# A change to a kernel

A Trainium2 kernel in raw Bass. Each change is traced through the code before it is run; then its result is given, and at the end why.

## The inputs

From the reference program:

~~~python
kernel_name = 'mk_adj_preln_d1_adj_r2_5029d9'
~~~

The reference program's inputs, by name, type and shape:

~~~text
x: float32 [2048, 256]
adj: int32 [2048, 2048]
nodemask: int32 [2048]
L0_gnn_h_target: float32 [2048, 256]
L0_gnn_ln1_scale: float32 [256]
L0_gnn_ln1_bias: float32 [256]
L0_gnn_Wq: float32 [256, 256]
L0_gnn_bq: float32 [256]
L0_gnn_Wk: float32 [256, 256]
L0_gnn_bk: float32 [256]
L0_gnn_Wv: float32 [256, 256]
L0_gnn_bv: float32 [256]
L0_gnn_Wo: float32 [256, 256]
L0_gnn_bo: float32 [256]
L0_gnn_ln2_scale: float32 [256]
L0_gnn_ln2_bias: float32 [256]
L0_gnn_W1: float32 [256, 1024]
L0_gnn_W2: float32 [1024, 256]
~~~

## The kernel

This version passes the check below. Parts that the changes do not touch are left out, as marked.

~~~python
from contextlib import ExitStack
import concourse.bass as bass
from concourse import mybir
F32 = mybir.dt.float32
F16 = mybir.dt.float16
BF16 = mybir.dt.bfloat16
I32 = mybir.dt.int32
ALU = mybir.AluOpType
ACT = mybir.ActivationFunctionType
P = 128
N = 2048
D = 256
H = 8
HD = D // H
F = 4 * D
NT = N // P
DC = D // P
FC = F // P
TB = 512
TT = TB // P
NTB = N // TB
HALF = N // 2
UNITS = NTB * H
STEPS = NT
PAIRS = 2 * TT
TILES = UNITS * STEPS
# ... lines 27 to 29 left out
RAMP = PAIRS
ROWS = 3 * HD
SHIFT_ROW = ROWS
# ... lines 33 to 37 left out
SHIFT_MAX = 65504.0
MEAN_W = 2.0 ** -11
# ... lines 40 to 66 stand in the diff
        return "qp", k + 1, QP_AT[r, s]
    if k > 0 and (r, s) in CT_AT:
        return "cT", k - 1, CT_AT[r, s]
    if k > 0 and (r, s) in WO_AT:
# ... lines 71 to 83 stand in the diff
def early_pair(e):
    return e // PAIRS, e % TT, e % PAIRS // TT
def pairs_at(u, j):
    if u == 0:
        first = RAMP + (2 * j if j < 6 else j + 6)
# ... lines 89 to 104 stand in the diff
    return i % 2, 1 + (k - 1) * TT + i // 2 + 1
def masks_dve(k, i):
    return PAIRS * k + i + 1
def gnn_kernel(nc, x, adj, nodemask, h_target, ln1_scale, ln1_bias, Wq, bq, Wk, bk, Wv, bv, Wo, bo,
               ln2_scale, ln2_bias, W1, W2, out):
    with ExitStack() as top:
# ... lines 111 to 114 left out
        def sem(name):
            return top.enter_context(nc.semaphore(name))
# ... lines 117 to 129 left out
        q_stage = sb("q_stage", [P, 2, DC, TB], F16)
# ... lines 131 to 140 left out
        shift = sb("shift", [P, TT, SHIFT_ROW + 1], F16)
# ... lines 142 to 161 left out
        LN1_G, LN1_B, BK, BQ, BO, BV, LN2_G, LN2_B, RES_B, Q_B = (cols[:, i, :] for i in range(10))
# ... lines 163 to 180 left out
        w1 = w_f32[:, 0:DC * F].rearrange("p (c n) -> p c n", c=DC)
# ... lines 182 to 184 left out
        xin = mask_nat[:, 0, :, :].rearrange("p t s -> p (t s)").bitcast(F32).rearrange("p (t d) -> p t d", d=D)
        rows2 = adj_in[:, :, :].bitcast(F32).rearrange("p b s -> p (b s)")[:, 0:2 * D].rearrange("p (k d) -> p k d", k=2)
# ... lines 187 to 192 left out
        early = [psum(f"early{i}", [P, HALF]) for i in range(2)]
        score = [psum(f"score{i}", [P, TB]) for i in range(2)]
        ctx = psum("ctx", [P, TB])
        aux = psum("aux", [P, TB])
        ctx_v = ctx[:, 0:TT * VW].rearrange("p (t w) -> p t w", w=VW)
        up = score
        row = [early[1][:, i * TB:i * TB + D] for i in range(2)]
        hp = [early[0][:, c * TB:(c + 1) * TB] for c in range(DC)]
# ... lines 201 to 206 stand in the diff
        dve_link, act_link, pool_link = sem("dve_link"), sem("act_link"), sem("pool_link")
        node_01, turned, node_ready, bc_ready, bc_done = sem("node_01"), sem("turned"), sem("node_ready"), sem("bc_ready"), sem("bc_done")
        negx_ready, z_done, var_z, std_done, rstd_done = sem("negx_ready"), sem("z_done"), sem("var_z"), sem("std_done"), sem("rstd_done")
        var_t, std_t_done, rstd_t_done = sem("var_t"), sem("std_t_done"), sem("rstd_t_done")
        xh_src, xh_tgt = sem("xh_src"), sem("xh_tgt")
        tp_ready, nT_done, nT_masked = sem("tp_ready"), sem("nT_done"), sem("nT_masked")
        kq_ready, kq_hi, kq_lo = sem("kq_ready"), sem("kq_hi"), sem("kq_lo")
        bias_mm, res_b, q_b = sem("bias_mm"), sem("res_b"), sem("q_b")
        v_ready, v_hi, v_lo = sem("v_ready"), sem("v_hi"), sem("v_lo")
        mask_dve = sem("mask_dve")
        early_ready, max_done = sem("early_ready"), sem("max_done")
        shift_ready = sem("shift_ready")
        score_ready, exp_done = sem("score_ready"), sem("exp_done")
        lo_sem = {"dve": sem("lo_dve"), "pool": sem("lo_pool")}
        ctx_done, ctx_out = sem("ctx_done"), sem("ctx_out")
        aux_ready, aux_done = sem("aux_ready"), sem("aux_done")
# ... lines 223 to 226 left out
        w_in, w_scaled, w_hi, w_lo = [sem(f"w_in{i}") for i in range(2)], sem("w_scaled"), sem("w_hi"), sem("w_lo")
        rows_in, xin_in = sem("rows_in"), sem("xin_in")
# ... lines 229 to 231 left out
        t1_done, m2_done, r_done = sem("t1_done"), sem("m2_done"), sem("r_done")
# ... lines 233 to 237 left out
        def adj_home(k, i):
# ... lines 239 to 244 stand in the diff
            return (score if i < 4 else (ctx, aux))[i % 2][:, :]
        def raw_of(k):
            return raw[:, k % 2, :].rearrange("p (t h w) -> p t h w", t=TT, h=H)
        def q_block(k):
            return qT[:, k % 2, :, :]
        def mask_ready(eng, k, h):
            eng.wait_ge(mask_dve, masks_dve(k, h * TT + TT - 1))
        def masks_free(eng, k):
# ... lines 253 to 259 stand in the diff
            @block.sync
            def _(sp):
                def rows(dram, c):
                    return dram[c * TB:(c + 1) * TB, :].rearrange("(t p) d -> p t d", p=P)
                def load_adj(k, i):
                    h, t = half_of(i)
                    slot, use = adj_use(k, i)
                    if k > 0:
                        kk, ii = (k, i - 2) if i >= 2 else (k - 1, i + PAIRS - 2)
                        sp.wait_ge(mask_dve, masks_dve(kk, ii))
                    sp.dma_start(adj_home(k, i), adj[k * TB + t * P:k * TB + (t + 1) * P, h * HALF:(h + 1) * HALF]).then_inc(
                        adj_here[slot], 16)
# ... lines 272 to 287 stand in the diff
                for i, v in enumerate((ln1_scale, ln1_bias, bk, bq, bo, bv, ln2_scale, ln2_bias)):
                    sp.dma_start(vec_r[DC * i:DC * (i + 1), :], v.rearrange("(c p) -> c p", p=P)).then_inc(vec_in, 16)
                sp.dma_start(wo[:, :, :], Wo.rearrange("(c p) n -> p c n", p=P)).then_inc(wo_in, 16)
                sp.dma_start(src[:, TT:2 * TT, :], rows(x, 1)).then_inc(x_in[1], 16)
                sp.dma_start(wq[:, :, :], Wq.rearrange("(c p) n -> p c n", p=P)).then_inc(wq_in, 16)
                sp.dma_start(src[:, 2 * TT:3 * TT, :], rows(x, 2)).then_inc(x_in[2], 16)
                sp.dma_start(wkv[:, 0, :, :], Wk.rearrange("(c p) n -> p c n", p=P)).then_inc(wk_in, 16)
                sp.dma_start(src[:, 3 * TT:4 * TT, :], rows(x, 3)).then_inc(x_in[3], 16)
                sp.dma_start(wkv[:, 1, :, :], Wv.rearrange("(c p) n -> p c n", p=P)).then_inc(wv_in, 16)
                for i in range(TT):
                    load_adj(0, i)
# ... lines 299 to 328 stand in the diff
                for i in range(4):
                    sp.wait_ge(stored[i], NT // 4 * 16)
            @block.tensor
            def _(pe):
                def mm(dst, w, m, start, stop, **more):
                    return nc.tensor.matmul(dst, w, m, start=start, stop=stop, **more)
# ... lines 335 to 347 left out
                def project(g):
# ... lines 349 to 351 left out
                        pe.wait_ge(nT_done, DC)
# ... lines 353 to 365 stand in the diff
                    if i == 0:
                        pe.wait_ge(bc_done, 2)
                        pe.wait_ge(wv_in, 16)
                    elif i in (2, 3):
                        pe.wait_ge(nT_done, DC * (len(GROUPS) - 1) + i - 1)
                    elif i in (4, 5):
                        pe.wait_ge(kq_lo, DC * (len(GROUPS) - 1) + i - 3)
                    elif i > 5:
                        pe.wait_ge(v_lo, i - 1)
                    for two in range(2):
                        n = 2 * i + two
                        for c in range(DC):
                            last = mm(bank[:, two * D:(two + 1) * D], nT[:, n // TT, c, n % TT * P:(n % TT + 1) * P],
                                      wkv[:, 1, c, :], c == 0, c == DC - 1)
                    last.then_inc(v_ready, 1)
                def early_scores(e, i):
                    u, t, half = early_pair(e)
                    k, h = divmod(u, H)
                    if i == 0:
# ... lines 385 to 391 stand in the diff
                            for c in (2 * half, 2 * half + 1):
# ... lines 393 to 400 stand in the diff
                    if i == 1:
                        last.then_inc(early_ready, 1)
                def scores(n):
                    u, m = divmod(n, STEPS)
                    k, h = divmod(u, H)
                    if m == 0:
                        pe.wait_ge(aux_done, AUX["shift", u] + 1)
# ... lines 408 to 420 left out
                    last.then_inc(score_ready, 1)
                def context(n):
                    u, m = divmod(n, STEPS)
                    if m == 0:
                        if u == 0:
# ... lines 426 to 432 stand in the diff
                            pe.wait_ge(mean_done, 2)
                        mm(ctx_v, dead_w[:, :], mean_v[:, head_of(u % H), 0:VW].unsqueeze(1).to_broadcast([P, TT, VW]), False, False,
                           skip_group_check=True)
                    v_h = v_sb[:, m, head_of(u % H), 0:VW]
                    for t in range(TT):
                        part = slice(t * P, (t + 1) * P)
                        mm(ctx_v[:, t, :], prob_hi(n % SLOTS)[:, part], v_h, m == 0 and t == 0, False, skip_group_check=True)
                        last = mm(ctx_v[:, t, :], prob_lo[:, n % SLOTS, part], v_h, False, m == STEPS - 1, skip_group_check=True)
                    last.then_inc(ctx_done, 1)
                def aux_free(job):
# ... lines 443 to 450 stand in the diff
                        last = mm(aux[0:SHIFT_ROW + 1, t * P:(t + 1) * P], shift[:, t, :], ident16[:, :], True, True)
                    last.then_inc(aux_ready, 1)
# ... lines 453 to 458 stand in the diff
                    last.then_inc(aux_ready, 1)
                def turn_context(k, c):
                    pe.wait_ge(cn_done, TT * (k + 1))
                    aux_free(("cT", k, c))
                    for t in range(TT):
                        last = nc.tensor.transpose(aux[:, t * P:(t + 1) * P], cnorm[:, t, c * P:(c + 1) * P], ident32[:, :])
                    last.then_inc(aux_ready, 1)
                def out_row(k, t):
                    if t % 2 == 0:
                        aux_free(("wo", k, t // 2))
                    dst = aux[:, t % 2 * D:(t % 2 + 1) * D]
                    for c in range(DC):
                        mm(dst, cT[:, c, t * P:(t + 1) * P], wo[:, c, :], c == 0, False, skip_group_check=True)
                    for c in range(DC):
                        last = mm(dst[:, c * P:(c + 1) * P], nTq[:, k % 2, c, t * P:(t + 1) * P], ident32[:, :], False,
                                  c == DC - 1, skip_group_check=True)
                    if t % 2 == 1:
                        last.then_inc(aux_ready, 1)
# ... lines 477 to 493 left out
                def up_bias():
                    pe.wait_ge(w_in[0], 16)
                    aux_free(("bf", 0))
                    for f in range(FC):
                        for c in range(DC):
                            last = mm(aux[:, f:f + 1], w1[:, c, f * P:(f + 1) * P], LN2_B[:, c:c + 1], c == 0, c == DC - 1)
                    last.then_inc(aux_ready, 1)
# ... lines 501 to 532 left out
                values(1)
# ... lines 534 to 548 stand in the diff
                for u in range(UNITS):
                    k, r = divmod(u, H)
                    for s in range(STEPS):
# ... lines 552 to 555 left out
                        for e in todo[:-1]:
                            if s % 2 == 0:
                                for i in range(2):
                                    early_scores(e, i)
                        for e in todo[-1:]:
# ... lines 561 to 568 stand in the diff
                            for c in range(DC):
# ... lines 570 to 577 stand in the diff
                        if k > 0:
                            if (r, s) in CT_AT:
                                turn_context(k - 1, CT_AT[r, s])
# ... lines 581 to 600 left out
                def down_products(k):
# ... lines 602 to 604 left out
                    for t in range(TT):
# ... lines 606 to 608 left out
                        part = slice(t * P, (t + 1) * P)
# ... lines 610 to 613 left out
                def turn_block(k):
                    for c in range(DC):
                        if k > 1:
                            pe.wait_ge(h_lo, DC * (k - 2) + c + 1)
                        else:
                            pe.wait_ge(max_done, UNITS * PAIRS)
                        turn_normed(k, c, hp[c]).then_inc(hp_ready, 1)
                for f in range(FC):
# ... lines 622 to 635 stand in the diff
                        up_products(k, f)
# ... lines 637 to 641 left out
            def _(act):
# ... lines 643 to 649 left out
                def rectify(c):
                    act.wait_ge(negx_ready, c + 1)
                    for t in range(TT):
                        n = c * TT + t
                        nc.scalar.activation(src[:, n, :], src[:, n, :], ACT.Relu, bias=neg_x[:, n:n + 1]).then_inc(z_done, 1)
# ... lines 655 to 658 left out
                def target_deviation(k):
                    act.wait_ge(var_t, TT * (k + 1))
                    part = slice(k * TT, (k + 1) * TT)
                    nc.scalar.activation(rstd_t[:, part], mv_t[:, part, 1], ACT.Sqrt, bias=eps_c).then_inc(std_t_done, 1)
                def features(g):
                    what = GROUPS[g]
                    for c in range(DC):
                        act.wait_ge(tp_ready, DC * g + c + 1)
                        if what == "t0":
                            dst, bias = nTq[:, 0, c, :], RES_B
                            act.wait_ge(res_b, 1)
                        else:
                            dst, bias = nT[:, what, c, :], LN1_B
                        affine(dst, score[c][:, :], LN1_G[:, c:c + 1], bias[:, c:c + 1]).then_inc(nT_done, 1)
                def high_parts(g):
                    what = GROUPS[g]
                    for m in range(DC):
                        act.wait_ge(kq_ready, DC * g + m + 1)
                        if what == "t0":
                            act.wait_ge(q_b, 1)
# ... lines 679 to 685 stand in the diff
                    nc.scalar.activation(v_sb[:, 2 * i:2 * i + 2, :, 0:HD], bank, ACT.Copy).then_inc(v_hi, 1)
                def exponential(n):
                    act.wait_ge(score_ready, n + 1)
                    if n >= SLOTS:
                        act.wait_ge(ctx_done, n - SLOTS + 1)
                    elif n == 0:
                        act.wait_ge(mask_dve, PAIRS)
# ... lines 693 to 710 left out
                def mean_out(g):
                    job_here("mean", g)
                    nc.scalar.activation(mean_f[:, g * TT:(g + 1) * TT, :],
                                         aux[:, 0:TT * 2 * HD].rearrange("p (h w) -> p h w", h=TT), ACT.Copy).then_inc(aux_done, 1)
# ... lines 715 to 717 left out
                def context_T(k, c):
                    job_here("cT", k, c)
                    nc.scalar.activation(cT[:, c, :], aux[:, :], ACT.Copy).then_inc(aux_done, 1)
                def rows_out(k, i):
                    job_here("wo", k, i)
                    nc.scalar.activation(tgt[:, k * TT + 2 * i:k * TT + 2 * i + 2, :].rearrange("p t d -> p (t d)"), aux[:, :],
                                         ACT.Copy).then_inc(aux_done, 1)
# ... lines 725 to 731 left out
                def query_features(k, c):
                    job_here("qT", k, c)
                    affine(nTq[:, k % 2, c, :], aux[:, :], LN1_G[:, c:c + 1], RES_B[:, c:c + 1]).then_inc(aux_done, 1)
                def query_high(k, m):
                    job_here("qp", k, m)
                    nc.scalar.activation(q_stage[:, 0, m, :], aux[:, :], ACT.Identity, bias=Q_B[:, m:m + 1]).then_inc(q_hi, 1)
                def bias_out():
                    job_here("bf", 0)
# ... lines 740 to 746 stand in the diff
                        w, hi, j = w2, w2_hi, i - 4
                    flat = [a.rearrange("p c n -> p (c n)")[:, j * TB:(j + 1) * TB] for a in (hi, w)]
                    nc.scalar.activation(flat[0], flat[1], ACT.Copy).then_inc(w_hi, 1)
# ... lines 750 to 755 left out
                for i in range(2):
                    act.wait_ge(bc_ready, i + 1)
                    nc.scalar.activation(node_bc[:, i * HALF:(i + 1) * HALF], early[i][:, :], ACT.Copy).then_inc(bc_done, 1)
                deviation(0)
# ... lines 760 to 773 stand in the diff
                high_values(1)
# ... lines 775 to 777 left out
                features(4)
                high_parts(3)
                high_values(2)
# ... lines 781 to 786 stand in the diff
                    exponential(n)
                for u in range(UNITS):
                    k, r = divmod(u, H)
                    for s in range(STEPS):
# ... lines 791 to 795 left out
                        job = aux_job(u, s + 2)
                        if job == ("shift", u + 1):
# ... lines 798 to 812 stand in the diff
                            if (r, s - 1) in CT_AT:
# ... lines 814 to 828 stand in the diff
                context_out(UNITS - 1)
                def gelus(k, f):
# ... lines 831 to 834 left out
                    nc.scalar.activation(gelu[:, f % 2, :], up[f % 2][:, :], ACT.Gelu_apprx_tanh,
                                         bias=bias_f[:, f:f + 1]).then_inc(gelu_ready, 1)
# ... lines 837 to 840 left out
                def block_high(k):
                    for c in range(DC):
                        act.wait_ge(hp_ready, DC * (k - 1) + c + 1)
                        if k > 1 and c == 0:
                            act.wait_ge(up_ready, FC * (k - 1))
# ... lines 846 to 859 stand in the diff
                for f in range(FC):
# ... lines 861 to 865 left out
            def _(dve):
# ... lines 867 to 890 left out
                def first_stats(c):
                    dve.wait_ge(x_in[c], 16)
                    part = slice(c * TT, (c + 1) * TT)
                    link(stats_of(st_x, mv_x, lambda t: src[:, c * TT + t, :], c * TT))
                    nc.vector.tensor_scalar(neg_x[:, part], mv_x[:, part, 0], -1.0, None, ALU.mult).then_inc(negx_ready, 1)
                def second_stats(c):
                    part = slice(c * TT, (c + 1) * TT)
# ... lines 898 to 901 left out
                def second_scale(c):
                    part = slice(c * TT, (c + 1) * TT)
                    dve.wait_ge(std_done, c + 1)
                    link(nc.vector.reciprocal(rstd_z[:, part], std_z[:, part]))
                    nc.vector.scalar_tensor_tensor(out=neg_z[:, part], in0=mv_z[:, part, 0], scalar=-1.0, in1=rstd_z[:, part],
                                                   op0=ALU.mult, op1=ALU.mult).then_inc(rstd_done, 1)
                def low_parts(g):
                    what = GROUPS[g]
                    for m in range(DC):
# ... lines 911 to 918 stand in the diff
                    tiles = slice(2 * i, 2 * i + 2)
                    nc.vector.tensor_tensor(v_sb[:, tiles, :, HD:2 * HD], bank, v_sb[:, tiles, :, 0:HD],
                                            ALU.subtract).then_inc(v_lo, 1)
                def make_mask(k, i):
                    slot, use = adj_use(k, i)
                    dve.wait_ge(adj_here[slot], 16 * use)
                    if k > 0 and i == 0:
                        masks_free(dve, k)
                    nc.vector.tensor_scalar(mask_half(k, i), adj_home(k, i), 0.0, BIG, ALU.is_equal, ALU.mult).then_inc(mask_dve, 1)
                def maxima(e):
                    u, t, half = early_pair(e)
                    k = u // H
                    if u % H == 0 and t == 0:
                        mask_ready(dve, k, half)
                    dve.wait_ge(early_ready, e + 1)
                    if e >= 2:
                        dve.wait_ge(max_done, e - 1)
                    dve.nop(nofuse=True)
                    nc.vector.tensor_tensor_reduce(out=early[e % 2][:, :], in0=early[e % 2][:, :],
                                                   in1=mask_nat[:, k % 2, t, half * HALF:(half + 1) * HALF], scale=1.0,
                                                   scalar=half_max[:, u % 2, 0, t:t + 1] if half else -SHIFT_MAX,
                                                   op0=ALU.subtract, op1=ALU.max,
                                                   accum_out=half_max[:, u % 2, half, t:t + 1]).then_inc(max_done, 1)
# ... lines 942 to 995 left out
                nc.vector.tensor_scalar(wq[:, :, :], wq[:, :, :], INV_SQRT_HD, None, ALU.mult).then_inc(wq_scaled, 1)
# ... lines 997 to 999 left out
                nc.vector.scalar_tensor_tensor(out=Q_B, in0=BQ, scalar=INV_SQRT_HD, in1=aux[:, 0:DC], op0=ALU.mult,
                                               op1=ALU.subtract).then_inc(q_b, 1)
                second_stats(1)
# ... lines 1003 to 1032 stand in the diff
                for u in range(UNITS):
                    k, r = divmod(u, H)
                    for j in range(PAIRS):
# ... lines 1036 to 1041 left out
                            low_part(n)
                        for e in pairs_at(u, j):
# ... lines 1044 to 1049 stand in the diff
                            if r == 0 and j == 1:
                                denominators(k - 1)
                            if (r, j) in NORM_AT:
# ... lines 1053 to 1061 stand in the diff
                    nc.vector.tensor_tensor(g_lo[:, k % 2, f, :], gelu[:, f % 2, :], g_hi[:, k % 2, f, :],
                                            ALU.subtract).then_inc(g_lo_done, 1)
# ... lines 1064 to 1109 left out
            def _(pool):
# ... lines 1111 to 1121 left out
                def source_norm(c):
                    pool.wait_ge(rstd_done, c + 1)
                    for t in range(TT):
                        n = c * TT + t
                        affine(src[:, n, :], rstd_z[:, n:n + 1], neg_z[:, n:n + 1]).then_inc(xh_src, 1)
                def target_norm(k, t):
                    if k < 3:
                        pool.wait_ge(rstd_t_done, k + 1)
                        scale, bias, i = rstd_t, neg_t, k * TT + t
                    else:
                        pool.wait_ge(rstd_l_done, 1)
                        scale, bias, i = rstd_l, neg_l, TT + t
                    affine(tgt[:, k * TT + t, :], scale[:, i:i + 1], bias[:, i:i + 1]).then_inc(xh_tgt, 1)
                def drop_sources(c):
                    for d in range(DC):
                        pool.wait_ge(nT_done, DC * (c + 1) + d + 1)
                        nc.gpsimd.tensor_tensor(nT[:, c, d, :], nT[:, c, d, :], node_bc[:, c * TB:(c + 1) * TB],
                                                ALU.mult).then_inc(nT_masked, 1)
                def context_sum(k, t):
# ... lines 1141 to 1149 stand in the diff
                                 for a in ((w1_lo, w1, w1_hi) if i < 4 else (w2_lo, w2, w2_hi)))
                    nc.gpsimd.tensor_tensor(lo, w, hi, ALU.subtract).then_inc(w_lo, 1)
# ... lines 1152 to 1162 left out
                for t in range(TT):
                    target_norm(0, t)
# ... lines 1165 to 1174 stand in the diff
                nc.gpsimd.memset(mean_v[:, :, 2 * HD:VS], 1.0).then_inc(mean_done, 1)
# ... lines 1176 to 1182 stand in the diff
                            nc.gpsimd.tensor_tensor(mean_t, mean_f[:, :, 0:HD], mean_f[:, :, HD:2 * HD], ALU.add).then_inc(mean_sum, 1)
                        if u == 0 and m == 12:
# ... lines 1185 to 1187 left out
                        if k > 0 and (r, m) in SUM_AT:
# ... lines 1189 to 1198 stand in the diff
                for k in range(NTB):
                    if k == 0:
                        pool.wait_ge(aux_ready, AUX["hT", 0, 1] + 1)
# ... lines 1202 to 1214 left out
def kernel(**inputs):
# ... lines 1216 to 1221 left out
    for name in _INS:
        a = np.ascontiguousarray(inputs[name])
        arrays[f"in_{name}"] = a
        args.append(nc.dram_tensor(f"in_{name}", a.shape, mb.dt.from_np(a.dtype), kind="ExternalInput").ap())
# ... lines 1226 to 1229 left out
~~~

## The check

Each version is built for the chip and then run in the instruction-level simulator with its race detector on. The run must end, and the outputs must be finite and agree with the reference within bounds. A version can fail by a data race, a semaphore race, a deadlock, NaN or inf, wrong values, a read of memory that it has not written, or a refusal by the build. The simulator fills memory that was never written with NaN and refuses most reads of bytes that still belong to an earlier tile.

## Change 1, to the kernel above

~~~diff
--- before.py
+++ after.py
@@ -40,27 +40,29 @@
 DEAD_W = 2.0 ** -67
 PLACE = 12 * 16
 FIRST = 3 * 16
+REST = PLACE - FIRST
 GROUPS = ("t0", 0, 1, 2, 3)
 SHIFT_STEP = 8
-MEAN_AT = {(0, 1): 0, (0, 4): 1}
 CT_AT = {(2, 1): 0, (2, 4): 1}
 WO_AT = {(2, 11): 0, (3, 1): 1}
 QT_AT = {(3, 5): 0, (3, 11): 1}
 QP_AT = {(4, 1): 0, (4, 11): 1}
-HT_AT = {(7, 1): 0, (7, 4): 1}
-BF_AT = {(0, 4): 0}
-MASK_DVE = [(0, 6), (1, 2), (1, 7), (2, 4), (3, 1), (4, 1), (4, 5), (5, 2)]
-SUM_AT = [(0, 5), (0, 11), (1, 3), (1, 9)]
-NORM_AT = [(0, 4), (0, 7), (1, 3), (1, 6)]
-DVE_LO = (2, 6, 10, 14)
+HT_AT = {(5, 1): 0, (5, 4): 1}
+MASK_DVE = [(0, 6), (2, 1), (2, 4), (2, 7), (3, 7), (4, 3), (4, 7), (5, 3)]
+LOAD_AT = [0, 0, 0, 2, 2, 3, 4, 4]
+SUM_AT = [(0, 3), (0, 11), (1, 1), (1, 7)]
+NORM_AT = [(0, 5), (1, 1), (1, 3), (1, 5)]
+SCALE_AT = [2, 3, 4, 5]
+HIGH_AT = [3, 4, 5, 6, 7, 12, 13, 14]
+LOW_AT = [4, 5, 6, 7, 13, 14, 15, 21]
+BIAS_AT = STEPS + 2
+DVE_LO = [(2, 6, 10, 14)] * (UNITS - 2) + [tuple(range(1, STEPS, 2))] * 2
 def head_of(r):
     return r % 2 * TT + r // 2
 def aux_job(u, s):
     k, r = divmod(u, H)
     if s == SHIFT_STEP + (u == 0):
         return ("shift", u + 1) if u + 1 < UNITS else None
-    if k == 0 and (r, s) in MEAN_AT:
-        return "mean", MEAN_AT[r, s]
     if k + 1 < NTB and (r, s) in QT_AT:
         return "qT", k + 1, QT_AT[r, s]
     if k + 1 < NTB and (r, s) in QP_AT:
@@ -71,13 +73,13 @@
         return "wo", k - 1, WO_AT[r, s]
     if k == NTB - 1 and (r, s) in HT_AT:
         return "hT", 0, HT_AT[r, s]
-    if k == NTB - 1 and (r, s) in BF_AT:
+    if u * STEPS + s == BIAS_AT:
         return "bf", 0
     return None
 def lead_width(k):
     return 2 * TT if k == 0 else TT
 def aux_numbers():
-    jobs = [("shift", 0)] + [aux_job(u, s) for u in range(UNITS) for s in range(STEPS) if aux_job(u, s)]
+    jobs = [("mean", 0), ("mean", 1), ("shift", 0)] + [aux_job(u, s) for u in range(UNITS) for s in range(STEPS) if aux_job(u, s)]
     jobs += [("cT", NTB - 1, c) for c in range(DC)] + [("wo", NTB - 1, i) for i in range(TT // 2)]
     return {job: i for i, job in enumerate(jobs)}
 AUX = aux_numbers()
@@ -89,16 +91,18 @@
         return range(first, first + (2 if j < 6 else 1))
     first = u * PAIRS + LEAD + j
     return range(first, min(first + 1, UNITS * PAIRS))
-def lo_done(n):
-    u, m = divmod(n, STEPS)
-    mine = len(DVE_LO)
-    if m in DVE_LO:
-        return "dve", u * mine + DVE_LO.index(m) + 1
-    return "pool", u * (STEPS - mine) + m - sum(x < m for x in DVE_LO) + 1
+def lo_counts():
+    count, done = {"dve": 0, "pool": 0}, []
+    for n in range(TILES):
+        who = "dve" if n % STEPS in DVE_LO[n // STEPS] else "pool"
+        count[who] += 1
+        done.append((who, count[who]))
+    return done
+LO_DONE = lo_counts()
 def lo_here(u, j):
-    first = [m for m in DVE_LO if m < 3] if u == 0 and j == 0 else []
-    soon = [u * STEPS + m for m in range(2 * j + 3, 2 * j + 5) if m % STEPS in DVE_LO]
-    return first + [n for n in soon if n < TILES]
+    first = [n for n in range(3)] if u == 0 and j == 0 else []
+    soon = range(u * STEPS + 2 * j + 3, u * STEPS + 2 * j + 5)
+    return [n for n in [*first, *soon] if n < TILES and LO_DONE[n][0] == "dve"]
 def adj_use(k, i):
     if k == 0:
         return i, 1
@@ -201,6 +205,7 @@
         x_in, tgt_in = [sem(f"x_in{i}") for i in range(NTB)], [sem(f"tgt_in{i}") for i in range(NTB)]
         vec_in, node_in, cols_ready, wk_in, wv_in, wq_in, wo_in = sem("vec_in"), sem("node_in"), sem("cols_ready"), sem("wk_in"), sem("wv_in"), sem("wq_in"), sem("wo_in")
         adj_here = [sem(f"adj_here{i}") for i in range(PAIRS)]
+        q_first = sem("q_first")
         k_first, k_placed, q_placed = [sem(f"k_first{i}") for i in range(NTB)], [sem(f"k_placed{i}") for i in range(NTB)], [sem(f"q_placed{i}") for i in range(NTB)]
         ones_placed = sem("ones_placed")
         made, zeroed, wq_scaled = sem("made"), sem("zeroed"), sem("wq_scaled")
@@ -239,6 +244,8 @@
             return adj0[i] if k == 0 else adj_in[:, i % 2, :]
         def prob_hi(slot):
             return prob[:, slot, :].bitcast(BF16).rearrange("p (t two) -> p t two", two=2)[:, :, 1]
+        def proj_bank(g, m):
+            return early[0][:, m * TB:(m + 1) * TB] if g == 1 else (ctx, aux)[m][:, :]
         def value_bank(i):
             if i < 2:
                 return early[1][:, i * TB:(i + 1) * TB]
@@ -253,7 +260,7 @@
             if k == 1:
                 for c in range(NTB):
                     eng.wait_ge(k_first[c], FIRST)
-                    eng.wait_ge(k_placed[c], PLACE - FIRST)
+                    eng.wait_ge(k_placed[c], REST)
             else:
                 eng.wait_ge(score_ready, (k - 1) * H * STEPS)
         with nc.Block() as block:
@@ -272,16 +279,17 @@
                 def place(dst, stage, g, part, r, done):
                     sp.dma_start(dst[r * HD:(r + 1) * HD, 2 * g:2 * g + 2, :].rearrange("p h t -> p (h t)"),
                                  stage[g * HD:(g + 1) * HD, part, :, :].rearrange("p m t -> p (m t)")).then_inc(done, 16)
-                def place_q(k):
-                    for g in range(TT):
+                def place_q(k, groups):
+                    for g in groups:
                         for r, part in enumerate((0, 1, 0)):
-                            place(q_block(k), q_stage, g, part, r, q_placed[k])
-                def place_k(c):
-                    sp.wait_ge(kq_hi, DC * (c + 2))
-                    sp.wait_ge(kq_lo, DC * (c + 2))
-                    for g in range(TT):
+                            place(q_block(k), q_stage, g, part, r, q_first if k == 0 and g == 0 else q_placed[k])
+                def place_k(c, groups):
+                    for g in groups:
                         for r, part in enumerate((0, 0, 1)):
                             place(kT[:, c, :, :], k_stage[:, c], g, part, r, k_placed[c] if g else k_first[c])
+                def staged(g):
+                    sp.wait_ge(kq_hi, DC * (g + 1))
+                    sp.wait_ge(kq_lo, DC * (g + 1))
                 sp.dma_start(src[:, 0:TT, :], rows(x, 0)).then_inc(x_in[0], 16)
                 sp.dma_start(tgt[:, 0:TT, :], rows(h_target, 0)).then_inc(tgt_in[0], 16)
                 sp.dma_start(node_i[:, :], nodemask.rearrange("(t p) -> t p", p=P)).then_inc(node_in, 16)
@@ -299,30 +307,43 @@
                 sp.wait_ge(made, 1)
                 sp.dma_start(kT[SHIFT_ROW:SHIFT_ROW + 1, :, :, :].rearrange("o c h t -> o (c h t)"), ones16[:, :]).then_inc(
                     ones_placed, 16)
-                sp.wait_ge(kq_hi, DC)
-                sp.wait_ge(kq_lo, DC)
-                place_q(0)
                 for c in (1, 2):
                     sp.dma_start(tgt[:, c * TT:(c + 1) * TT, :], rows(h_target, c)).then_inc(tgt_in[c], 16)
-                place_k(0)
+                staged(0)
+                place_q(0, range(1))
+                staged(1)
+                place_k(0, range(1))
                 for i in range(TT, PAIRS):
                     load_adj(0, i)
+                place_q(0, range(1, TT))
+                staged(2)
+                place_k(1, range(1))
+                place_k(0, range(1, TT))
+                staged(3)
+                place_k(2, range(1))
+                staged(4)
+                place_k(3, range(1))
                 for c in range(1, NTB):
-                    place_k(c)
+                    place_k(c, range(1, TT))
                 sp.dma_start(tgt[:, 3 * TT:4 * TT, :], rows(h_target, 3)).then_inc(tgt_in[3], 16)
                 sp.wait_ge(v_ready, NT // 2)
                 for i, (dst, w) in enumerate(((w1, W1), (w2, W2))):
                     sp.dma_start(dst, w.rearrange("(c p) n -> p c n", p=P)).then_inc(w_in[i], 16)
-                for k in range(1, NTB):
-                    for i in range(PAIRS):
-                        load_adj(k, i)
-                    sp.wait_ge(aux_done, AUX["qp", k, 1] + 1)
-                    place_q(k)
-                sp.wait_ge(mask_dve, masks_dve(NTB - 1, PAIRS - 1))
-                for i, v in enumerate((ln2_scale, ln2_bias)):
-                    sp.dma_start(rows2[:, i, :], v.partition_broadcast(P)).then_inc(rows_in, 16)
-                sp.wait_ge(score_ready, (NTB - 1) * H * STEPS)
-                sp.dma_start(xin, x.rearrange("(t p) d -> p t d", p=P)).then_inc(xin_in, 16)
+                for u in range(UNITS):
+                    k, r = divmod(u, H)
+                    if k + 1 < NTB:
+                        for i in range(PAIRS):
+                            if LOAD_AT[i] == r:
+                                load_adj(k + 1, i)
+                        if r == 4:
+                            sp.wait_ge(aux_done, AUX["qp", k + 1, 1] + 1)
+                            place_q(k + 1, range(TT))
+                    elif r == 0:
+                        sp.wait_ge(mask_dve, masks_dve(NTB - 1, PAIRS - 1))
+                        for i, v in enumerate((ln2_scale, ln2_bias)):
+                            sp.dma_start(rows2[:, i, :], v.partition_broadcast(P)).then_inc(rows_in, 16)
+                        sp.wait_ge(score_ready, (NTB - 1) * H * STEPS)
+                        sp.dma_start(xin, x.rearrange("(t p) d -> p t d", p=P)).then_inc(xin_in, 16)
                 for n in range(NT):
                     sp.wait_ge(y_done, n + 1)
                     sp.dma_start(out[n * P:(n + 1) * P, :], yout[:, n % 4, :]).then_inc(stored[n % 4], 16)
@@ -353,13 +374,15 @@
                     else:
                         pe.wait_ge(wk_in, 16)
                         pe.wait_ge(nT_masked, DC * (what + 1))
+                    if g == 1:
+                        pe.wait_ge(bc_done, 1)
                     for m in range(DC):
-                        if g > 0:
-                            pe.wait_ge(kq_lo, DC * (g - 1) + m + 1)
+                        if g > 1:
+                            pe.wait_ge(kq_lo, DC * (0 if g == 2 else g - 1) + m + 1)
                         for c in range(DC):
                             w = wq[:, c, m * P:(m + 1) * P] if what == "t0" else wkv[:, 0, c, m * P:(m + 1) * P]
                             r = nTq[:, 0, c, :] if what == "t0" else nT[:, what, c, :]
-                            last = mm((ctx, aux)[m][:, :], w, r, c == 0, c == DC - 1)
+                            last = mm(proj_bank(g, m), w, r, c == 0, c == DC - 1)
                         last.then_inc(kq_ready, 1)
                 def values(i):
                     bank = value_bank(i)
@@ -385,7 +408,7 @@
                         if e >= 2:
                             pe.wait_ge(max_done, e - 1)
                         if e == 0:
-                            pe.wait_ge(bc_done, 1)
+                            pe.wait_ge(kq_lo, 2 * DC)
                         if e == 1:
                             pe.wait_ge(v_lo, 2)
                         if u in (0, 2) and t == 0:
@@ -393,8 +416,12 @@
                                 if u == 0:
                                     pe.wait_ge(k_first[c], FIRST)
                                 else:
-                                    pe.wait_ge(k_placed[c], PLACE - FIRST)
-                        if e % (H * PAIRS) == 0:
+                                    pe.wait_ge(k_placed[c], REST)
+                        if e == 0:
+                            pe.wait_ge(q_first, FIRST)
+                        elif e == 2 * PAIRS:
+                            pe.wait_ge(q_placed[0], REST)
+                        elif e % (H * PAIRS) == 0:
                             pe.wait_ge(q_placed[k], PLACE)
                     last = mm(early[e % 2][:, i * TB:(i + 1) * TB], q_block(k)[0:ROWS, h, t * P:(t + 1) * P],
                               kT[0:ROWS, 2 * half + i, h, :], True, True)
@@ -426,7 +453,7 @@
                             pe.wait_ge(v_lo, NT // 2)
                         else:
                             pe.wait_ge(ctx_out, u)
-                    who, count = lo_done(n)
+                    who, count = LO_DONE[n]
                     pe.wait_ge(lo_sem[who], count)
                     if m == STEPS - 1:
                         if u == 0:
@@ -443,8 +470,6 @@
                     if AUX[job] > 0:
                         pe.wait_ge(aux_done, AUX[job])
                 def shift_row(u):
-                    if u == 0:
-                        pe.wait_ge(v_lo, NT // 2)
                     pe.wait_ge(shift_ready, u + 1)
                     aux_free(("shift", u))
                     for t in range(TT):
@@ -453,6 +478,7 @@
                 def sum_values(g):
                     aux_free(("mean", g))
                     pe.wait_ge(zeroed, 3)
+                    pe.wait_ge(v_lo, NT // 2)
                     for n in range(NT):
                         last = mm(aux[:, 0:TT * 2 * HD].rearrange("p (h w) -> p h w", h=TT), mean_w[:, :],
                                   v_sb[:, n, g * TT:(g + 1) * TT, 0:2 * HD], n == 0, n == NT - 1)
@@ -534,15 +560,20 @@
                 turn_rows(4)
                 project(3)
                 values(2)
+                for i in range(2):
+                    early_scores(0, i)
                 project(4)
-                for e in range(TT):
+                for e in range(1, TT):
                     for i in range(2):
                         early_scores(e, i)
-                    values(e + 3)
+                    values(e + 2)
+                values(6)
                 values(7)
                 for e in range(TT, RAMP):
                     for i in range(2):
                         early_scores(e, i)
+                    if e >= RAMP - 2:
+                        sum_values(e - RAMP + 2)
                 shift_row(0)
                 for n in range(AHEAD):
                     scores(n)
@@ -561,8 +592,8 @@
                             early_scores(e, s % 2)
                         if aux_job(u, s) == ("shift", u + 1):
                             shift_row(u + 1)
-                        if k == 0 and (r, s) in MEAN_AT:
-                            sum_values(MEAN_AT[r, s])
+                        if n == BIAS_AT:
+                            up_bias()
                         if k + 1 < NTB:
                             if (r, s) in QT_AT:
                                 turn_targets(k + 1, QT_AT[r, s])
@@ -570,8 +601,6 @@
                                 if (r, s - c) in QP_AT:
                                     queries(k + 1, QP_AT[r, s - c], c)
                         else:
-                            if (r, s) in BF_AT:
-                                up_bias()
                             if (r, s) in HT_AT:
                                 aux_free(("hT", 0, HT_AT[r, s]))
                                 turn_normed(0, HT_AT[r, s], aux).then_inc(aux_ready, 1)
@@ -622,14 +651,15 @@
                     up_products(0, f)
                     if f == 3:
                         turn_block(1)
-                for c in range(DC):
-                    turn_context(NTB - 1, c)
+                    if f in (5, 6):
+                        turn_context(NTB - 1, f - 5)
                 for f in range(FC):
                     up_products(1, f)
-                    if f == 3:
+                    if f in (1, 3):
+                        for t in (f - 1, f):
+                            out_row(NTB - 1, t)
+                    if f == 5:
                         turn_block(2)
-                for t in range(TT):
-                    out_row(NTB - 1, t)
                 down_products(0)
                 for k in range(2, NTB):
                     for f in range(FC):
@@ -679,7 +709,7 @@
                             dst, bias = q_stage[:, 0, m, :], Q_B
                         else:
                             dst, bias = k_stage[:, what, 0, m, :], BK
-                        nc.scalar.activation(dst, (ctx, aux)[m][:, :], ACT.Identity, bias=bias[:, m:m + 1]).then_inc(kq_hi, 1)
+                        nc.scalar.activation(dst, proj_bank(g, m), ACT.Identity, bias=bias[:, m:m + 1]).then_inc(kq_hi, 1)
                 def high_values(i):
                     act.wait_ge(v_ready, i + 1)
                     bank = value_bank(i).rearrange("p (t h d) -> p t h d", t=2, h=H)
@@ -740,7 +770,7 @@
                     nc.scalar.activation(bias_f[:, :], aux[:, 0:FC], ACT.Copy).then_inc(aux_done, 1)
                 def weight_high(i):
                     if i < 4:
-                        act.wait_ge(w_scaled, i // 2 + 1)
+                        act.wait_ge(w_scaled, i + 1)
                         w, hi, j = w1, w1_hi, i
                     else:
                         act.wait_ge(w_in[1], 16)
@@ -760,14 +790,14 @@
                 features(0)
                 rectify(1)
                 features(1)
+                rectify(2)
                 deviation(1)
-                rectify(2)
                 high_parts(0)
                 rectify(3)
                 deviation(2)
                 high_parts(1)
+                features(2)
                 deviation(3)
-                features(2)
                 high_values(0)
                 features(3)
                 high_parts(2)
@@ -781,6 +811,10 @@
                 high_parts(4)
                 for i in range(3, NT // 2):
                     high_values(i)
+                act.wait_ge(q_first, FIRST)
+                act.wait_ge(q_placed[0], REST)
+                for g in range(2):
+                    mean_out(g)
                 negated(0)
                 row_out(0)
                 for n in range(AHEAD):
@@ -798,15 +832,17 @@
                             negated(u + 1)
                         if aux_job(u, s - 1) == ("shift", u + 1):
                             row_out(u + 1)
-                        if k == 0 and (r, s - 1) in MEAN_AT:
-                            mean_out(MEAN_AT[r, s - 1])
+                        if n - 1 == BIAS_AT:
+                            bias_out()
+                        if s == 6 and u in HIGH_AT:
+                            weight_high(HIGH_AT.index(u))
                         if u == 0 and s == 10:
                             mean_high()
                         if k + 1 < NTB:
                             if (r, s - 1) in QT_AT:
                                 query_features(k + 1, QT_AT[r, s - 1])
                             if (r, s - 2) in QP_AT:
-                                if QP_AT[r, s - 2] == 0:
+                                if k > 0 and QP_AT[r, s - 2] == 0:
                                     act.wait_ge(q_placed[k], PLACE)
                                 query_high(k + 1, QP_AT[r, s - 2])
                         if k > 0:
@@ -814,15 +850,11 @@
                                 context_T(k - 1, CT_AT[r, s - 1])
                             if (r, s - 2) in WO_AT:
                                 rows_out(k - 1, WO_AT[r, s - 2])
-                            if r == 5 and s == 15:
+                            if r == 4 and s == 1:
                                 row_deviation(k - 1, lead_width(k - 1))
-                            if r == 6 and s in (2, 4, 7, 11):
+                            if r == 5 and s in (2, 4, 7, 11):
                                 second_norm(k - 1, (2, 4, 7, 11).index(s))
                         if k == NTB - 1:
-                            if (r, s - 1) in BF_AT:
-                                bias_out()
-                            if r in (2, 3, 4, 5) and s in (6, 14):
-                                weight_high(2 * (r - 2) + (s == 14))
                             if (r, s - 1) in HT_AT:
                                 job_here("hT", 0, HT_AT[r, s - 1])
                                 normed_high(0, HT_AT[r, s - 1], aux[:, :])
@@ -846,14 +878,14 @@
                         normed_high(k, c, hp[c])
                 for f in range(FC):
                     gelus(0, f)
+                    if f in (5, 6):
+                        context_T(NTB - 1, f - 5)
                 block_high(1)
-                for c in range(DC):
-                    context_T(NTB - 1, c)
                 for f in range(FC):
                     gelus(1, f)
+                    if f in (2, 4):
+                        rows_out(NTB - 1, f // 2 - 1)
                 block_high(2)
-                for i in range(TT // 2):
-                    rows_out(NTB - 1, i)
                 row_deviation(NTB - 1, lead_width(NTB - 1))
                 for t in range(TT):
                     second_norm(NTB - 1, t)
@@ -911,8 +943,12 @@
                         dve.wait_ge(kq_hi, DC * g + m + 1)
                         bias = Q_B if what == "t0" else BK
                         hi, lo = ((q_stage[:, i, m, :] if what == "t0" else k_stage[:, what, i, m, :]) for i in range(2))
-                        nc.vector.scalar_tensor_tensor(out=lo, in0=(ctx, aux)[m][:, :], scalar=bias[:, m:m + 1], in1=hi,
+                        nc.vector.scalar_tensor_tensor(out=lo, in0=proj_bank(g, m), scalar=bias[:, m:m + 1], in1=hi,
                                                        op0=ALU.add, op1=ALU.subtract).then_inc(kq_lo, 1)
+                def scale_weight(i):
+                    dve.wait_ge(aux_ready, AUX["bf", 0] + 1)
+                    part = w1[:, i // 2, i % 2 * TB:(i % 2 + 1) * TB]
+                    nc.vector.tensor_scalar(part, part, LN2_G[:, i // 2:i // 2 + 1], None, ALU.mult).then_inc(w_scaled, 1)
                 def low_values(i):
                     dve.wait_ge(v_hi, i + 1)
                     bank = value_bank(i).rearrange("p (t h d) -> p t h d", t=2, h=H)
@@ -1003,30 +1039,28 @@
                 second_scale(1)
                 first_stats(3)
                 second_stats(2)
-                low_parts(0)
                 second_scale(2)
                 second_stats(3)
+                low_parts(0)
                 low_parts(1)
                 second_scale(3)
-                for i in range(2):
-                    make_mask(0, i)
                 low_values(0)
-                for i in range(2, TT):
-                    make_mask(0, i)
                 for k in range(1, 3):
                     target_stats(k)
                 low_parts(2)
                 low_values(1)
-                make_mask(0, 4)
+                for i in range(TT):
+                    make_mask(0, i)
                 low_parts(3)
                 low_values(2)
-                make_mask(0, 5)
+                maxima(0)
+                make_mask(0, 4)
                 low_parts(4)
-                for e in range(TT):
+                for e in range(1, TT):
                     maxima(e)
-                    low_values(e + 3)
-                    if e < 2:
-                        make_mask(0, e + 6)
+                    low_values(e + 2)
+                    make_mask(0, e + 4)
+                low_values(6)
                 low_values(7)
                 for e in range(TT, RAMP):
                     maxima(e)
@@ -1044,6 +1078,8 @@
                             maxima(e)
                         if u == 0 and j in (4, 5):
                             target_norm(j - 3)
+                        if j == 6 and u in SCALE_AT:
+                            scale_weight(SCALE_AT.index(u))
                         if k + 1 < NTB and (r, j) in MASK_DVE:
                             make_mask(k + 1, MASK_DVE.index((r, j)))
                         if k > 0:
@@ -1053,9 +1089,9 @@
                                 context_norm(k - 1, NORM_AT.index((r, j)))
                             if r == 2 and j < TT and k == 1:
                                 next_stats(NTB - 1, j)
-                            if r == 5 and 3 <= j < 3 + TT:
+                            if r == 3 and 3 <= j < 3 + TT:
                                 lead_stats(k - 1, j - 3, j == 2 + TT)
-                            if r == 6 and j == 1:
+                            if r == 4 and j == 2:
                                 lead_scale(k - 1, lead_width(k - 1))
                 def gelu_low(k, f):
                     dve.wait_ge(g_hi_done, FC * k + f + 1)
@@ -1141,9 +1177,6 @@
                     pool.wait_ge(ctx_out, (k + 1) * H)
                     r = raw_of(k)[:, t, :, :]
                     nc.gpsimd.tensor_tensor(r[:, :, 0:HD], r[:, :, 0:HD], r[:, :, HD:2 * HD], ALU.add).then_inc(csum_done, 1)
-                def scale_weight(c):
-                    pool.wait_ge(aux_ready, AUX["bf", 0] + 1)
-                    nc.gpsimd.tensor_scalar(w1[:, c, :], w1[:, c, :], LN2_G[:, c:c + 1], None, ALU.mult).then_inc(w_scaled, 1)
                 def weight_low(i):
                     pool.wait_ge(w_hi, i + 1)
                     lo, w, hi = (a.rearrange("p c n -> p (c n)")[:, i % 4 * TB:(i % 4 + 1) * TB]
@@ -1165,10 +1198,12 @@
                 source_norm(0)
                 pool.wait_ge(bc_done, 2)
                 drop_sources(0)
-                for c in range(1, NTB):
-                    source_norm(c)
-                for c in range(1, NTB):
-                    drop_sources(c)
+                source_norm(1)
+                source_norm(2)
+                drop_sources(1)
+                source_norm(3)
+                drop_sources(2)
+                drop_sources(3)
                 nc.gpsimd.memset(v_sb[:, :, :, 2 * HD:VS], 1.0).then_inc(zeroed, 1)
                 nc.gpsimd.memset(shift[:, :, :], 0.0).then_inc(zeroed, 1)
                 nc.gpsimd.memset(mean_w[:, :], MEAN_W).then_inc(zeroed, 1)
@@ -1176,7 +1211,7 @@
                 for u in range(UNITS):
                     k, r = divmod(u, H)
                     for m in range(STEPS):
-                        if m not in DVE_LO:
+                        if m not in DVE_LO[u]:
                             low_part(u * STEPS + m)
                         if u == 0 and m == 6:
                             pool.wait_ge(aux_done, AUX["mean", 1] + 1)
@@ -1189,10 +1224,8 @@
                             context_sum(k - 1, SUM_AT.index((r, m)))
                         if k + 1 < NTB and r == 2 and m in (0, 1, 3, 4):
                             target_norm(k + 1, (0, 1, 3, 4).index(m))
-                        if k == NTB - 1 and r == 1 and m in (3, 10):
-                            scale_weight((3, 10).index(m))
-                        if k == NTB - 1 and r in (3, 4, 5, 6) and m in (4, 12):
-                            weight_low(2 * (r - 3) + (m == 12))
+                        if m == 12 and u in LOW_AT:
+                            weight_low(LOW_AT.index(u))
                 for t in range(TT):
                     context_sum(NTB - 1, t)
                 pool.wait_ge(rows_in, 32)
~~~

### Trace

1. The hunks, in order.
 - Tables: `MEAN_AT` and `BF_AT` go. `HT_AT`, `MASK_DVE`, `SUM_AT`, `NORM_AT` and `DVE_LO` change. `LOAD_AT`, `SCALE_AT`, `HIGH_AT`, `LOW_AT`, `BIAS_AT` and `REST` are new.
 - `aux_numbers` puts both mean jobs first; `lo_counts` replaces `lo_done`.
 - `q_first` and `proj_bank` are new (group 1 projects into `early[0]`).
 - SP places q and k in pieces.
 - PE reorders early scores, values, means, bias and the tail.
 - ACT reorders deviations, means, weight highs and the tail.
 - DVE reorders masks and low parts and takes `scale_weight`; Pool reorders norms and drops.

2. Projection banks. Is `early[0]` free when group 1 writes it? Its former use is the broadcast, which ACT copies with `.then_inc(bc_done, 1)`, and PE now has `if g == 1: pe.wait_ge(bc_done, 1)`. Each m takes 512 fp32, one whole bank. Readers are `high_parts(1)` and then `low_parts(1)`, whose lo waits for kq_hi. Early score 0 now waits `kq_lo` 4, the end of low_parts(1). Group 2 writes ctx/aux after kq_lo 1 and 2 (group 0), group 3 after 5 and 6, group 4 after 7 and 8. Every reuse has its reader counted.

3. q placement. Group 0 sends three DMAs to `q_first`: 48 = FIRST. Groups 1 to 3 send nine to `q_placed[0]`: 144 = 192-48 = REST. PE waits 48 at e=0. Group g holds positions 2g and 2g+1 of the `h` axis, so u=0 and 1 need only group 0; u=2 starts at e=16 = `2 * PAIRS` and waits 144. These are full totals, as the Trainium skill requires of DMA semaphores. ACT waits both before overwriting `q_stage` for block 1, and the printed wait for PLACE is now guarded by `k > 0`, so 192 is not asked of `q_placed[0]` there.

4. Start-up cycle. ACT runs rectify(2) before deviation(1); does DVE reach first_stats(2) before second_scale(1)? first_stats(3) directly follows second_scale(1), and `negx_ready` is counted by chunk, so first_stats(2) lies earlier. second_scale(2) needs deviation(2), which follows high_parts(0) and rectify(3). Those need project(0) and first_stats(3), neither behind second_scale(2). deviation(3) now follows features(2), which needs rstd_done 2 and Pool's source_norm(1), not second_scale(3). Pool's drop_sources(1) needs features(2) and precedes source_norm(3); drop_sources(2) needs features(3), fed by source_norm(2). No cycle closes.

5. Ramp by hand. Early 0 needs k_first[0] and k_first[1]; the latter follows `staged(2)`, kq counts 6, so low_parts(2). DVE does that before maxima(0). PE: values(2), early 0, project(4) (kq_lo 7 and 8, from low_parts(3), before maxima(0)). DVE then does mask 4, low_parts(4), and for e=1,2,3: maxima, low values 3,4,5, masks 5,6,7. values(6) asks v_lo 5 (low_values(4)); values(7) asks v_lo 6 (low_values(5)). maxima(0) asks mask count 4, with masks 0 to 3 made; maxima(4) asks 8, with all made. k_first[2] and [3] for e=4 follow staged(3) and staged(4).

6. Weight load against mask 7. Previously mask 7 preceded low_values(5); now it follows it, so `v_ready` 8 no longer implies mask 7. Could the W1/W2 load hit `adj0[7]`? The home of `w_f32` is left out. The load's guard is the last use of nT, and no printed line puts it on `adj0`. Exponential 0 still waits `mask_dve` 8. No fault follows.

7. Means. sum_values runs after e=6 and e=7 and waits zeroed 3 and v_lo 8. That takes over the wait removed from `shift_row(0)` and covers the aux bank that held values(7). AUX numbers are 0, 1 and shift 2; shift_row(0) waits aux_done 2. ACT does both means before row_out(0). Pool's wait of AUX mean 1 + 1 = 2 agrees.

8. Low-part owners. `lo_here` spans 0 to 2, then u*16+3 to u*16+18, so each tile once. Unit 0 filters to tile 2. At u=29, j=7 it gives 465 and 466; with odd ownership in unit 30 DVE takes 465, and Pool skips it by `m not in DVE_LO[u]`. At u=31, j=6 gives 511, the last. LO_DONE counts in ascending order, as both engines issue.

9. Weights. BIAS_AT is 18, u=1 s=2: no other aux job stands there. up_bias reads w1 after `w_in[0]`; DVE scaling waits aux_ready of bf. Pieces 0 to 3 are (c, half) = (0,0),(0,1),(1,0),(1,1), the same flat 512 columns as weight_high, which waits w_scaled i+1. Scales run at u=2 to 5, highs at u=3 to 6, lows at u=4 to 7; Pool waits w_hi i+1. The DVE operands are fp32 SBUF with a [P,1] scalar, legal. The homes of w1_hi and its fellows are left out, so writing them at u=3 rather than u=26 is decided by no printed line. `n` in ACT's loop is likewise set in omitted lines.

10. Block pipeline. SP's loads stay in order 0 to 7 and then place_q, so `LOAD_AT` moves nothing across a wait. Load 7 asks mask 5, made at (4,3). lead_stats at r=3 follows rows_out; row_deviation at (4,1), lead_scale at (4, j=2) and second_norm at r=5 keep that order. `rstd_l[0:TT]` is rewritten in the next block, after its second_norm; target_norm(3) uses entries from TT up. hT at (5,1) and (5,4) meets no other job, and block 0's second_norm ran at k=1. SUM at (0,3) waits ctx_out 8, which ACT gives without any lo past tile 127.

11. Tail. At f=5 and 6 PE turns context 3; ACT runs context_T after gelus(0,5) and (0,6). cT 1 waits aux_done of cT 0, which ACT gives before gelus(0,6)'s successor. out_row 2 at f=3 waits wo 0, copied after gelus(1,2), and up product 2 is issued already. rows_out(1) after gelus(1,4) follows PE's up 4. turn_context needs `cn_done` 16: if DVE normalised context 3 behind gelu_low(0,7), this would lock. Those DVE lines are left out; Pool's context_sum(3) comes right after its loop. No cycle is shown.

12. Forecast: no printed line yields a fault. The riskiest new access is project(1) writing `early[0]`, closed by `pe.wait_ge(bc_done, 1)` before it and `pe.wait_ge(kq_lo, 2 * DC)` after it. The remaining doubt is the unseen homes of the weight parts and DVE's tail order. A pass is expected.

Verdict before the run: it passes the check (chance of passing: 71 in 100).

### Result

The version passed the check. It also gave the right result on a Trainium2 chip.

## Why change 1 passed

A near version deadlocked:

~~~text
DeadlockException: Deadlock detected!
simulate(): machine quiescent with 53 timeline(s) still parked — deadlock:
  core 0 I-10482: parked on SemWait { wait: SyncWait { sync_type: semaphore, id: 132, ant_name: Some("q_placed0"), wait_mode: sem_ge_imm, wait_value: Some(192), wait_reg: None }, receive_overhead_ns: 4 }
  core 0 I-12753: parked on SemWait { wait: SyncWait { sync_type: semaphore, id: 192, ant_name: Some("q_hi"), wait_mode: sem_ge_imm, wait_value: Some(1), wait_reg: None }, receive_overhead_ns: 7 }
[cut]
~~~

From that version to this one:

~~~diff
--- before.py
+++ after.py
@@ -843,5 +843,5 @@
                                 query_features(k + 1, QT_AT[r, s - 1])
                             if (r, s - 2) in QP_AT:
-                                if QP_AT[r, s - 2] == 0:
+                                if k > 0 and QP_AT[r, s - 2] == 0:
                                     act.wait_ge(q_placed[k], PLACE)
                                 query_high(k + 1, QP_AT[r, s - 2])
~~~

The easy place to break is the semaphore for block 0's query staging. `place_q` now sends group 0's three DMAs to `q_first` (48) and the other nine to `q_placed[0]`, which can therefore reach only 9 × 16 = 144 = `REST`. `PLACE` is still 192.

PE's waits follow the split: `q_first` 48 at `e == 0` and `q_placed[0]` 144 at `e == 2 * PAIRS`. ACT once waited `q_placed[k]` for `PLACE` before refilling `q_stage`. For k = 0 that total no longer exists, so `if k > 0 and QP_AT[r, s - 2] == 0:` skips the wait. The reuse stays safe because ACT has already passed `act.wait_ge(q_first, FIRST)` and `act.wait_ge(q_placed[0], REST)` ahead of `mean_out`. Together these cover all twelve DMAs. For k > 0 all twelve still go to `q_placed[k]`, so 192 is reached.

The near version lacks only `k > 0`. Its I-10482 is parked on `q_placed0` at 192, the line that differs. I-12753, parked on `q_hi` at 1, is likely a later stage starved of the first `query_high`; the message does not name the engines. The rule, that a wait needs increments summing to its value, comes from the code's counts and the message. The separate chip result was correct.

The trace in hindsight. The forecast was right. Step 3 decided it: 48 plus 144, PE's waits matched to them, and 192 not asked of `q_placed[0]`. Step 12 named the `early[0]` bank as riskiest, but step 3 had closed the spot where the near version hung.

Step 8 is false in "At u=29, j=7 it gives 465 and 466" and "DVE takes 465": 29 × 16 + 17 = 481 and 482, and DVE takes 481, which is m = 1 of unit 30. Its conclusion stands.

Steps 6, 9 and 11 rested on left-out lines: the home of `w_f32`, the homes of the weight parts, and DVE's tail order. The pass shows no lock in the tail and no race found there by the simulator; the addresses remain unprinted.

To carry over. When a change splits one semaphore's DMAs over two, recount every wait on the old one, on each engine and for each block index. Where a wait is skipped because its total can no longer be reached, check that earlier waits on the same engine cover all the split DMAs.
